# A change to a kernel

A Trainium2 kernel in raw Bass. Each change is traced through the code before it is run; then its result is given, and at the end why.

## The inputs

From the reference program:

~~~python
kernel_name = 'mk_gnn_preln_d4_gnn_r8_20fe96'
~~~

The reference program's inputs, by name, type and shape:

~~~text
x: float32 [6250, 128]
src: int32 [106250]
dst: int32 [106250]
L0_gnn_mlp_w1: float32 [256, 64]
L0_gnn_mlp_b1: float32 [64]
L0_gnn_mlp_w2: float32 [64, 1]
L0_gnn_mlp_b2: float32 [1]
L0_gnn_conv_w: float32 [128, 128]
L0_gnn_conv_b: float32 [128]
L1_gnn_W1: float32 [128, 256]
L1_gnn_b1: float32 [256]
L1_gnn_W2: float32 [256, 128]
L1_gnn_b2: float32 [128]
L2_gnn_Wm1: float32 [128, 256]
L2_gnn_bm1: float32 [256]
L2_gnn_Wm2: float32 [256, 128]
L2_gnn_bm2: float32 [128]
L2_gnn_Wn1: float32 [256, 256]
L2_gnn_bn1: float32 [256]
L2_gnn_Wn2: float32 [256, 128]
L2_gnn_bn2: float32 [128]
L3_gnn_W0: float32 [128, 128]
L3_gnn_b0: float32 [128]
L3_gnn_W1: float32 [128, 128]
L3_gnn_b1: float32 [128]
L3_gnn_W2: float32 [128, 128]
L3_gnn_b2: float32 [128]
~~~

## The kernel

This version passes the check below. Parts that the changes do not touch are left out, as marked.

~~~python
import concourse.bass as bass
from concourse import mybir
from contextlib import ExitStack
P = 128
N = 6250
E = 106250
D = 128
MH = 64
HID = 256
EPS = 1e-5
WIN_SHIFT = 7
NW = -(-N // P)
# ... lines 13 to 16 left out
T = -(-E // P)
TC = -(-T // P)
TPAD = TC * P
STEPS = T + NW - 1
S = 4
RING = 6
HELD = 8
SUMS = 4
LOW = 3
KEYS = 4
GROUPS = -(-STEPS // S)
KPAD = TPAD
FAR = 1 << 20
PARTS = 3
# ... lines 31 to 37 stand in the diff
RUNS = -(-E // RUN)
SLOTS = RUNS - 1
RA = RUNS // S
COLS = RUNS * RUN_TILES
SCATTERS = COLS // S
EARLY = GROUPS * 2 // 3
DUMP = (1 << SRC_BITS) - 1
HALVES = ((0, 25), (25, DB))
# ... lines 46 to 53 stand in the diff
def pipeline(count, stages):
    for at in range(count + max(lag for lag, _ in stages)):
        for lag, stage in stages:
# ... lines 57 to 60 left out
        self.eng, self.sem, self.n = eng, sem, 0
# ... lines 62 to 66 left out
def build(nc, a, out):
    f32, i32, bf16, f16 = mybir.dt.float32, mybir.dt.int32, mybir.dt.bfloat16, mybir.dt.float16
    ALU, ACT, AX = mybir.AluOpType, mybir.ActivationFunctionType, mybir.AxisListType
    ENG = mybir.EngineType
    table = nc.dram_tensor("table", (NB * P, MH + D), f32, kind="Internal").ap()
    h_rows = nc.dram_tensor("h_rows", (GROUPS, P, S * D), f32, kind="Internal").ap()
    low_list = nc.dram_tensor("low_list", (KPAD, P), bf16, kind="Internal").ap()
    edge_list = [nc.dram_tensor(n, (TPAD, P), i32, kind="Internal").ap() for n in ("src_list", "dst_list")]
    key_list = nc.dram_tensor("key_list", (KPAD, P), f32, kind="Internal").ap()
    adj = nc.dram_tensor("adj", (BLOCKS * P << ROW_BITS, 1), f16, kind="Internal").ap()
    adj_rows = adj.rearrange("(w p r) o -> w p (r o)", p=P, r=1 << ROW_BITS)
    with ExitStack() as ctx, ExitStack() as early:
        def sb(name, shape, dt=f32, at=ctx):
            return at.enter_context(nc.sbuf_tensor(name, shape, dt))
        def sem(name):
            return ctx.enter_context(nc.semaphore(name))
        x = sb("x", [P, NB, D])
# ... lines 84 to 89 stand in the diff
        deg_ok = sb("deg_ok", [P, 2, NB])
        ident = sb("ident", [P, P])
        chunk = sb("chunk", [P, CB, D])
# ... lines 93 to 109 left out
        src_of = sb("src_of", [P, KPAD], i32, early)
        local_dst = sb("local_dst", [P, KPAD], f32, early)
        window_of = sb("window_of", [P, KPAD], i32, early)
        weight = sb("weight", [P, KPAD], f32, early)
        tile_of = sb("tile_of", [P, TC], i32, early)
        h = sb("h", [P, NB, D], f32, early)
        dst_mlp = sb("dst_mlp", [P, NB, PARTS, MH], bf16, early)
        key = sb("key", [P, KPAD], f32, early)
        key_row = sb("key_row", [P, KEYS, S, P], f32, early)
        chunk_of = sb("chunk_of", [P, KPAD], f32, early)
        chunk_iota = sb("chunk_iota", [P, PARTS, DB], f32, early)
        inv_parts = sb("inv_parts", [P, PARTS, DB], bf16, early)
# ... lines 122 to 124 left out
        keep = sb("keep", [P, 2, S], i32, early)
        dumped = sb("dumped", [P, 2, S], i32, early)
        dump = sb("dump", [P, S], i32, early)
        carry_p = sb("carry_p", [P, 1], f32, early)
        dump_f = sb("dump_f", [P, S], f32, early)
        pad = sb("pad", [P, 2], i32, early)
        first_weight = sb("first_weight", [P, P], f32, early)
        window_iota = sb("window_iota", [P, P], f32, early)
        window_iota_b = sb("window_iota_b", [P, P], bf16, early)
# ... lines 134 to 139 stand in the diff
        last_step = sb("last_step", [P, TC], f32, early)
        tile_iota = sb("tile_iota", [P, TC], f32, early)
        new_weight = sb("new_weight", [P, 2, S], f32, early)
        rest = sb("rest", [P, 2, S], f32, early)
        weight_parts = sb("weight_parts", [P, 2, S, PARTS + 1], bf16, early)
# ... lines 145 to 148 left out
        with ExitStack() as first:
            step_iota = sb("step_iota", [P, KPAD], f32, first)
            window_f = sb("window_f", [P, KPAD], f32, first)
            rows_n = sb("rows_n", [P, 2, TC, P], f32, first)
            src_nat = sb("src_nat", [P, KPAD], f32, first)
# ... lines 154 to 159 stand in the diff
        low_i = src_i.rearrange("p (c j) -> p c j", c=TC)
        low_b = rows_n[:, 1, :, :].rearrange("p c j -> p (c j)").bitcast(bf16)[:, 0:TC * P].rearrange("p (c j) -> p c j", c=TC)
        key_rows = src_nat[:, :].rearrange("p (c j) -> p c j", c=TC)
        with ExitStack() as turned:
            rows = sb("rows", [P, RING, S, D], f32, turned)
# ... lines 165 to 167 left out
            inv_all = sb("inv_all", [P, S, PARTS, DB], f32, turned)
# ... lines 169 to 178 left out
        halves = sb("halves", [P, AR, HALF_C, P], f16)
        parts = [sb(f"parts{k}", [P, NB, PARTS, D], bf16) for k in range(2)]
        spare_parts = sb("spare_parts", [P, PARTS, D], bf16)
        summed_f = sb("summed_f", [P, D])
        source = sb("source", [P, 2, D])
# ... lines 184 to 191 left out
        zero16 = slot_of[:, :, :].rearrange("p w j -> p (w j)").bitcast(f16)
        rows_i = h.ap().rearrange("p b d -> p (b d)").bitcast(i32)[:, 0:2 * TC * P].rearrange(
            "p (e c j) -> p e c j", e=2, c=TC)
        reached = acc.ap().rearrange("p b d -> p (b d)")[:, 0:TC * KPAD].rearrange("p (c k) -> p c k", c=TC)
        rows_f = acc.ap().rearrange("p b d -> p (b d)")[:, 0:2 * TC * P].rearrange("p (e c j) -> p e c j", e=2, c=TC)
        ps = ctx.enter_context(nc.psum_tensor("ps", [P, 4096], f32))
        BANK = 512
        products = ps[:, 0:SUMS * BANK].rearrange("p (r s d) -> p r s d", r=SUMS, s=S)
        ps_onehot_t = ps[:, 0:2 * BANK].bitcast(bf16).rearrange("p (r n) -> p r n", r=2)[:, :, 0:S * P].rearrange(
            "p r (s e) -> p r s e", s=S)
        ps_mlp = ps[:, 4 * BANK:6 * BANK].rearrange("p (r s m) -> p r s m", r=2, m=MH)
        ps_deg = ps[:, 6 * BANK:6 * BANK + NW * (PARTS + 1)]
        ps_inv = ps[:, 4 * BANK:8 * BANK].rearrange("p (r h n) -> p r h n", r=2, h=2)[:, :, :, 0:S // 2 * PARTS * DB].rearrange(
            "p r h (s t c) -> p r h s t c", s=S // 2, t=PARTS)
        ps_t = ps[:, 0:CN]
        ps_out = ps[:, 2 * BANK:2 * BANK + CN].rearrange("p (b d) -> p b d", b=CB)
        ps_tile_halves = ps[:, 0:2 * BANK].rearrange("p (h k) -> p h k", h=2)[:, :, 0:KPAD // 2]
        ps_tile_t = ps[:, 2 * BANK:2 * BANK + TC]
        ps_edges = ps[:, 3 * BANK:3 * BANK + 2 * TC * P].rearrange("p (e k) -> p e k", e=2)
        ps_changes = ps[:, 3 * BANK:5 * BANK].rearrange("p (h k) -> p h k", h=2)[:, :, 0:KPAD // 2]
# ... lines 212 to 217 stand in the diff
        ps_up = ps[:, 4 * BANK:4 * BANK + 2 * D].rearrange("p (h d) -> p h d", h=2)
        ps_down = ps[:, 5 * BANK:5 * BANK + D]
        def signals(name):
# ... lines 221 to 235 left out
        GCN1 = dict(kind="gcn1", up=w_up["L1_gnn_W1"], up_b=b_col["L1_gnn_b1"], down=w_down["L1_gnn_W2"])
        MESSAGE = dict(kind="message", up=w_up["L2_gnn_Wm1"], up_b=b_col["L2_gnn_bm1"], down=w_down["L2_gnn_Wm2"])
        UPDATE = dict(kind="update", up=w_up2, up_b=b_col["L2_gnn_bn1"], down=w_down["L2_gnn_Wn2"])
        GCN3A = dict(kind="gcn3", conv=w_conv["L3_gnn_W0"], b=b_row["L3_gnn_b0"])
        GCN3B = dict(kind="gcn3", conv=w_conv["L3_gnn_W1"], b=b_row["L3_gnn_b1"])
        GCN3C = dict(kind="last", conv=w_conv["L3_gnn_W2"], b=b_row["L3_gnn_b2"])
        LAYER = [GCN1, MESSAGE, UPDATE, GCN3A, GCN3B, GCN3C]
# ... lines 243 to 257 left out
        low_set = sem("low_set")
        low_stored = sem("low_stored")
        inverses_split = sem("inverses_split")
# ... lines 261 to 266 stand in the diff
        nat_changes = sem("nat_changes")
        changed_set = sem("changed_set")
        runs_counted = sem("runs_counted")
# ... lines 270 to 278 left out
        scattered = [sem(f"scattered{s}") for s in range(S)]
# ... lines 280 to 301 left out
        half_in = [sem(f"half_in{j}") for j in range(AR)]
        half_used = sem("half_used")
        merged = sem("merged")
        reduced = sem("reduced")
        spare_set = sem("spare_set")
# ... lines 307 to 313 left out
        tabled = sem("tabled")
# ... lines 315 to 323 left out
        def counted(p, g):
            first, many = (0, EARLY) if p == 0 else (EARLY, SCATTERS - EARLY)
            return range(first + many * g // GROUPS, first + many * (g + 1) // GROUPS)
# ... lines 327 to 331 left out
        def windows(g, engine):
            at = window_of[0:1, bass.ds(g * S, S)]
# ... lines 334 to 343 stand in the diff
        def _(sp):
            full = (TC - 1) * P
# ... lines 346 to 348 left out
            for e, name in enumerate(("src", "dst")):
                sp.dma_start(rows_i[:, e, 0:TC - 1, :],
                             a[name][0:full * P].rearrange("(c p j) -> p c j", p=P, j=P)).then_inc(rows_in, 16)
            sp.wait_ge(pads_set, 2)
            for e, name in enumerate(("src", "dst")):
                sp.dma_start(rows_i[0:rest_rows, e, TC - 1, :],
                             a[name][full * P:(full + rest_rows) * P].rearrange("(p j) -> p j", j=P)).then_inc(rows_in, 16)
                sp.dma_start(rows_i[rest_rows:rest_rows + 1, e, TC - 1, 0:E % P],
# ... lines 357 to 375 left out
            for g in range(GROUPS):
                rows_gathered(sp, g)
                sp.dma_start(h_rows[g].rearrange("p (s d) -> p s d", s=S), rows_0[:, g % RING, :, MH:MH + D]).then_inc(rows_kept[g % RING], 16)
                for n in counted(0, g + 3) if g + 3 < GROUPS else ():
                    load_keys(sp, n)
                if g % 4 == 0 and g // 4 < BLOCKS:
                    sp.dma_start(adj_rows[g // 4, :, 0:DB * P], zero16).then_inc(zeroed, 16)
                if g == 2:
                    sp.dma_start(adj_rows[0, :, DUMP * P:(DUMP + 1) * P], zero16[:, 0:P]).then_inc(zeroed, 16)
            for j in range(RING):
                sp.wait_ge(rows_kept[j], 16 * len(range(j, GROUPS, RING)))
            sp.wait_ge(inverses_split, 1)
            for g in range(GROUPS):
                after(sp, low_turned, g - LOW + 1)
                sp.dma_start(low_row[:, g % LOW, :], low_list[g * S:(g + 1) * S, :].rearrange("s e -> (s e)").partition_broadcast(P)
# ... lines 391 to 414 stand in the diff
            sp.wait_ge(MLP["stored"], 32 * NC)
            sp.wait_ge(low_stored, 16)
# ... lines 417 to 419 left out
        def _(pool):
            nc.gpsimd.iota(step_iota[:, :], [[1, KPAD]], base=0, channel_multiplier=0,
                           allow_small_or_imprecise_dtypes=True).then_inc(iotas, 1)
            nc.gpsimd.iota(tile_iota[:, :], [[P, TC]], base=0, channel_multiplier=1,
# ... lines 424 to 426 left out
            nc.gpsimd.memset(ones[:, :], 1.0).then_inc(iotas, 1)
            pool.wait_ge(iotas, 4)
            nc.gpsimd.affine_select(out=ident[:, :], in_=ones[:, :], compare_op=ALU.is_equal, fill=0.0, base=0,
                                    pattern=[[-1, P]], channel_multiplier=1).then_inc(iotas, 1)
            nc.gpsimd.affine_select(out=upto[:, :], in_=ones[:, :], compare_op=ALU.is_ge, fill=0.0, base=0,
                                    pattern=[[1, P]], channel_multiplier=-1).then_inc(iotas, 1)
            nc.gpsimd.affine_select(out=first_weight[:, :], in_=ones[:, :], compare_op=ALU.is_ge, fill=512.0, base=0,
# ... lines 434 to 442 left out
            nc.gpsimd.iota(dump[:, :], [[1, S]], base=DUMP * P, channel_multiplier=1 << ROW_BITS).then_inc(iotas, 1)
# ... lines 444 to 452 left out
            for e in range(2):
                for c in range(TC):
# ... lines 455 to 463 left out
            def scatter(g):
                pool.wait_ge(deduped, g + 1)
                for s in range(S):
                    k = g * S + s
                    after(pool, scattered[s], 16 * g)
                    nc.gpsimd.indirect_dma_start(out=adj[:, :], out_offset=bass.IndirectOffsetOnAxis(ap=place[:, k:k + 1], axis=0),
                                                 in_=count16[:, k:k + 1], in_offset=None, compute_op=ALU.add).then_inc(scattered[s], 16)
            pool.wait_ge(MLP["stored"], 32 * NC)
            for g in range(GROUPS):
                gather(g)
# ... lines 474 to 479 stand in the diff
            loads += [(w[:, :], a[n][:, :]) for n, w in list(w_conv.items()) + list(w_up.items())]
            loads += [(w[:, :, :], a[n].rearrange("(h p) d -> p h d", p=P)) for n, w in list(w_down.items()) + [("L2_gnn_Wn1", w_up2)]]
# ... lines 482 to 520 left out
            act.wait_ge(inverses, PARTS)
# ... lines 522 to 527 left out
            def take_root():
                roots[0] += 1
                act.wait_ge(d_var, roots[0])
                nc.scalar.activation(rstd_d[:, :], rstd_d[:, :], ACT.Sqrt).then_inc(d_root, 1)
            def copy_source(q, w):
                n = q * DB + w
                act.wait_ge(d_turned, n + 1)
                after(act, d_upped if "up" in LAYER[q] else d_multiplied, uppings(q) + w if "up" in LAYER[q] else n)
                if LAYER[q]["kind"] == "message":
                    nc.scalar.activation(source_t[:, 0, :], ps_turn[:, 0, :], ACT.Relu).then_inc(d_turned_sb, 1)
                elif LAYER[q]["kind"] == "update":
# ... lines 539 to 541 left out
            def relu_hidden(q, w):
                if "up" in LAYER[q]:
                    act.wait_ge(d_upped, uppings(q) + w + 1)
                    after(act, d_multiplied, q * DB + w)
                    for half in range(2):
                        last = nc.scalar.activation(hidden[:, half, :], ps_up[:, half, :], ACT.Relu,
                                                    bias=LAYER[q]["up_b"][:, half:half + 1])
                    last.then_inc(d_upped_sb, 1)
# ... lines 550 to 567 stand in the diff
            pe.wait_ge(iotas, 15)
            pe.wait_ge(reached_set, 1)
            for k0 in range(0, KPAD, KPAD // 2):
                for c in range(TC):
                    nc.tensor.matmul(ps_tile_halves[:, k0 // (KPAD // 2), :], ones[:, :], reached[:, c, k0:k0 + KPAD // 2],
                                     start=(c == 0), stop=(c == TC - 1))
            for k in range(TC):
                for c in range(TC):
# ... lines 576 to 581 stand in the diff
                    last = nc.tensor.transpose(ps_edges[:, e, c * P:(c + 1) * P], rows_n[:, e, c, :], ident[:, :])
            last.then_inc(nat_turned, 1)
            pe.wait_ge(nat_set, 1)
            ends = dst_nat[:, RUN_TILES - 1:RUN_TILES - 1 + RUN_TILES * SLOTS:RUN_TILES]
            for k in range(2):
                nc.tensor.matmul(ps_changes[:, k, :], shift[:, :], dst_nat[:, k * (KPAD // 2):(k + 1) * (KPAD // 2)], start=True, stop=True)
            nc.tensor.matmul(ps_carry_b, ident[:, P - 1:P].to_broadcast([P, P]), ends, start=True, stop=True)
            nc.tensor.matmul(ps_carry_p[0:SLOTS, :], ends, ident[:, P - 1:P], start=True, stop=True).then_inc(nat_changes, 1)
            pe.wait_ge(changed_set, 1)
            for k in range(2):
                last = nc.tensor.matmul(ps_runs[:, k, :], upto[:, :], changed[:, k * (KPAD // 2):(k + 1) * (KPAD // 2)], start=True, stop=True)
            last.then_inc(runs_counted, 1)
            pe.wait_ge(keys_set, 1)
            for c in range(TC):
# ... lines 596 to 598 left out
            for e in range(2):
                for c in range(TC):
# ... lines 601 to 650 left out
            def sum_rows(g):
                pe.wait_ge(onehots, GROUPS + g + 1)
# ... lines 653 to 665 left out
            pipeline(GROUPS, [(4, sum_degrees), (1, dst_half), (0, turn_onehots)])
            add_no_degrees(False)
            pe.wait_ge(inverses_split, 1)
            pipeline(GROUPS, [(0, spread_inverses), (2, sum_rows)])
# ... lines 670 to 699 stand in the diff
                    pe.wait_ge(sourced, (q - (q > LAYER.index(UPDATE))) * DB + w + 1)
                    nc.tensor.transpose(ps_turn[:, 0, :], source[:, 0, :], ident[:, :]).then_inc(d_turned, 1)
            def up(q, w):
                one = LAYER[q]
                if "up" in one:
                    pe.wait_ge(d_turned_sb, q * DB + w + 1)
                    after(pe, d_upped_sb, uppings(q) + w)
                    sources = 2 if one["kind"] == "update" else 1
                    for half in range(2):
                        for n in range(sources):
                            by = one["up"][:, n, half * P:(half + 1) * P] if sources > 1 else one["up"][:, half * P:(half + 1) * P]
                            last = nc.tensor.matmul(ps_up[:, half, :], by, source_t[:, n, :], start=(n == 0), stop=(n == sources - 1))
                    last.then_inc(d_upped, 1)
            def down(q, w):
                one = LAYER[q]
                after(pe, d_taken, q * DB + w)
                if "up" in one:
                    pe.wait_ge(d_upped_sb, uppings(q) + w + 1)
                    for half in range(2):
                        last = nc.tensor.matmul(ps_down, hidden[:, half, :], one["down"][:, half, :], start=(half == 0), stop=(half == 1))
                else:
                    pe.wait_ge(d_turned_sb, q * DB + w + 1)
                    last = nc.tensor.matmul(ps_down, source_t[:, 0, :], one["conv"][:, :], start=True, stop=True)
# ... lines 723 to 749 stand in the diff
        def _(dve):
            made = [0]
            def link(instruction):
                made[0] += 1
                instruction.then_inc(prep, 1)
                dve.wait_ge(prep, made[0])
            nc.vector.memset(rows_i[:, 0, TC - 1, :], 0).then_inc(pads_set, 1)
            nc.vector.memset(rows_i[:, 1, TC - 1, :], FAR).then_inc(pads_set, 1)
            nc.vector.memset(x[:, N // P:NB, :], 0.0).then_inc(x_pad_set, 1)
            nc.vector.memset(deg[:, :, :], 0.0)
            nc.vector.memset(key[:, COLS:KPAD], 0.0)
            nc.vector.memset(place[:, COLS:KPAD], 0)
            link(nc.vector.memset(weight_parts[:, :, :, :], 1.0))
            dve.wait_ge(rows_in, 16 * 6)
            nc.vector.tensor_copy(rows_n[:, :, :, :], rows_i[:, :, :, :]).then_inc(rows_n_set, 1)
            link(nc.vector.tensor_scalar(last_window_i[:, :], rows_i[:, 1, :, P - 1], WIN_SHIFT, None, ALU.arith_shift_right))
            link(nc.vector.tensor_copy(last_window[:, :], last_window_i[:, :]))
            dve.wait_ge(iotas, 15)
            link(nc.vector.scalar_tensor_tensor(last_step[:, :], last_window[:, :], float(NW - 1), tile_iota[:, :],
                                                ALU.min, ALU.add))
# ... lines 770 to 775 stand in the diff
                                         step_iota[:, :].rearrange("p (h k) -> p h k", h=2), ps_tile_halves, ALU.subtract))
            nc.vector.tensor_copy(window_of[:, :], window_f[:, :])
            dve.wait_ge(nat_turned, 1)
# ... lines 779 to 781 left out
            nc.vector.tensor_scalar(changed[:, :].rearrange("p (h k) -> p h k", h=2), ps_changes, 0.0, None,
                                    ALU.not_equal).then_inc(changed_set, 1)
            of_runs = dst_nat[:, RUN_TILES:COLS].rearrange("p (n t) -> p n t", t=RUN_TILES)
# ... lines 785 to 790 stand in the diff
            nc.vector.tensor_copy(src_i[:, :], src_nat[:, :])
            link(nc.vector.tensor_copy(dst_i[:, :], dst_nat[:, :]))
            nc.vector.tensor_scalar(pad[:, :], dst_i[:, E // P:E // P + 2], 19, None, ALU.arith_shift_right)
            link(nc.vector.tensor_scalar(place_n[:, :], dst_i[:, :], DUMP * P, ROW_BITS, ALU.bitwise_and, ALU.logical_shift_left))
            link(nc.vector.scalar_tensor_tensor(dst_i[:, :], dst_i[:, :], P - 1, place_n[:, :], ALU.bitwise_and, ALU.bitwise_or))
            link(nc.vector.tensor_scalar(place_n[:, :], src_i[:, :], P - 1, ROW_BITS, ALU.bitwise_and, ALU.logical_shift_left))
            nc.vector.tensor_tensor(dst_i[:, :], dst_i[:, :], place_n[:, :], ALU.bitwise_or)
            link(nc.vector.tensor_scalar(src_i[:, :], src_i[:, :], DUMP * P, None, ALU.bitwise_and))
            def by_tile(t):
                return t[:, 0:COLS].rearrange("p (a i r) -> p a i r", i=S, r=RUN_TILES)
            def by_group(t):
                return t[:, 0:COLS].rearrange("p (a r i) -> p a i r", i=S, r=RUN_TILES)
            for half in range(0, RA, 7):
                last = nc.vector.tensor_tensor(by_group(place)[:, half:min(half + 7, RA)], by_tile(dst_i)[:, half:min(half + 7, RA)],
                                               by_tile(src_i)[:, half:min(half + 7, RA)], ALU.bitwise_or)
            link(last)
            for k in range(2):
                at = COLS - 1 - (1 - k) * S
                last = nc.vector.copy_predicated(place[:, at:at + 1], pad[:, k:k + 1], dump[:, S - 1:S])
            link(last)
# ... lines 811 to 816 left out
            dve.wait_ge(steps_in, 16 * 2 * TC)
# ... lines 818 to 822 left out
            nc.vector.scalar_tensor_tensor(local_dst[:, :], window_f[:, :], -float(P), ps_edges[:, 1, :],
                                           ALU.mult, ALU.add).then_inc(steps_set, 1)
# ... lines 825 to 835 left out
            def normalize(p, i, own, into):
# ... lines 837 to 846 left out
                nc.vector.tensor_scalar(rstd[:, :], moments[:, :, 1], EPS, None, ALU.add).then_inc(p["variances"], 1)
# ... lines 848 to 870 left out
            def mlp_post(i, own):
                after(dve, MLP["stored"], i * 32)
                nc.vector.tensor_tensor(src_mlp[:, :, :], ps_out[:, :, 0:MH], row(b_mlp1, MH), ALU.add).then_inc(MLP["written"], 1)
# ... lines 874 to 910 left out
            def add_halves(g):
# ... lines 912 to 914 left out
                nc.vector.tensor_tensor(pre[:, g % 2], ps_mlp[:, g % 2, 0:S, :], rows_0[:, g % RING, :, 0:MH], ALU.add).then_inc(e_pre, 1)
            def reduce_logits(g):
                dve.wait_ge(e_gelu, g + 1)
                nc.vector.tensor_tensor(scaled[:, g % 2], gelu[:, g % 2], w_mlp2[:, :].unsqueeze(1).to_broadcast([P, S, MH]),
                                        ALU.mult).then_inc(e_scaled, 1)
                dve.wait_ge(e_scaled, g + 1)
                after(dve, e_tanh, g - 1)
                nc.vector.tensor_reduce(logit[:, g % 2], scaled[:, g % 2], AX.X, ALU.add).then_inc(e_logit, 1)
            def write_weights(g):
                dve.wait_ge(e_tanh, g + 1)
                now, left, split = new_weight[:, g % 2], rest[:, g % 2], weight_parts[:, g % 2]
                nc.vector.tensor_scalar(now, tanh_half[:, g % 2], 0.5, 0.5, ALU.mult, ALU.add).then_inc(splitting, 1)
# ... lines 927 to 940 left out
            for part in range(1, PARTS):
                nc.vector.tensor_tensor(deg[:, :, 0], deg[:, :, 0], deg[:, :, part], ALU.add).then_inc(inverses, 1)
# ... lines 943 to 945 left out
            nc.vector.tensor_scalar(dinv[:, :, :], both, 1.0, 1e-30, ALU.add, ALU.max).then_inc(inverses, 1)
            dve.wait_ge(degree_roots, 1)
            nc.vector.reciprocal(dinv[:, :, :], dinv[:, :, :]).then_inc(inverses, 1)
            dve.wait_ge(inverses, PARTS + 1)
            nc.vector.tensor_tensor(dinv[:, :, :], dinv[:, :, :], deg_ok[:, :, :], ALU.mult).then_inc(inverses, 1)
            dve.wait_ge(inverses, PARTS + 2)
# ... lines 952 to 961 left out
            def pick(g):
# ... lines 963 to 971 left out
                nc.vector.tensor_tensor(norm[:, j, :], inv_src[:, j, :], weight[:, g * S:(g + 1) * S], ALU.mult).then_inc(picked, 1)
                dve.wait_ge(picked, g + 1)
            def weigh_and_add(g):
                behind = g - SUMS + 2
                if behind >= 0:
                    window = windows(behind, ENG.DVE)
                    dve.wait_ge(summed, GROUPS + behind + 1)
                if g < GROUPS:
                    after(dve, summed, GROUPS + g - SUMS + 1 if g >= SUMS else 0)
                for s in range(S):
                    if behind >= 0:
                        after(dve, added, behind * S + s)
                        to = acc[:, bass.ds(window[s], 1), :].rearrange("p o d -> p (o d)")
                        nc.vector.tensor_tensor(to, to, products[:, behind % SUMS, s, :], ALU.add).then_inc(added, 1)
# ... lines 986 to 1000 left out
            dve.wait_ge(added, GROUPS * S)
            dve.wait_ge(zeroed, 16 * (BLOCKS + 1))
# ... lines 1003 to 1005 left out
            def conv0_pre(i, own):
                after(dve, CONV0["turned"], i)
                nc.vector.tensor_tensor(chunk[:, :, :], some(acc, i), inverse(0, i), ALU.mult).then_inc(CONV0["fed"], 1)
            def conv0_post(i, own):
# ... lines 1010 to 1015 left out
                to = [parts[0][:, bass.ds(i * CB, CB), part, :] for part in range(PARTS)]
                nc.vector.tensor_tensor(some(acc, i), table_f[:, :, :], inverse(1, i), ALU.mult)
# ... lines 1018 to 1031 left out
            def normalize_block(w, into):
                step(nc.vector.bn_stats(stats_d[:, :], x[:, w, :]))
                step(nc.vector.bn_aggr(moments_d[:, :], stats_d[:, :]))
                nc.vector.tensor_scalar(rstd_d[:, :], moments_d[:, 1:2], EPS, None, ALU.add).then_inc(d_var, 1)
                roots[0] += 1
# ... lines 1037 to 1064 stand in the diff
                    step(nc.vector.scalar_tensor_tensor(x[:, w, :], norm_d[:, :], 0.0, x[:, w, :], ALU.max, ALU.add))
                    normalize_block(w, source[:, 0, :]).then_inc(sourced, 1)
                    dve.wait_ge(sourced, DB + w + 1)
                    step(nc.vector.tensor_scalar(acc[:, w, :], source[:, 0, :], 0.0, None, ALU.max))
                else:
                    nc.vector.scalar_tensor_tensor(source[:, 0, :], summed_f[:, :], inv, acc[:, w, :], ALU.mult, ALU.add).then_inc(sourced, 1)
            def set_table(q, w):
                one = LAYER[q]
                kind = one["kind"]
                n = q * DB + w
                dve.wait_ge(d_multiplied, n + 1)
                inv = dinv[:, 1, w:w + 1]
                def taken(instruction):
                    instruction.then_inc(d_taken, 1)
                    dve.wait_ge(d_taken, n + 1)
                if kind == "gcn1":
                    taken(nc.vector.tensor_scalar(table_d[:, :], ps_down, inv, None, ALU.mult))
                elif kind == "message":
                    taken(nc.vector.tensor_tensor(table_d[:, :], ps_down, b_row["L2_gnn_bm2"][:, :], ALU.add))
                elif kind == "update":
                    taken(nc.vector.tensor_tensor(x[:, w, :], x[:, w, :], ps_down, ALU.add))
                    step(nc.vector.tensor_tensor(x[:, w, :], x[:, w, :], b_row["L2_gnn_bn2"][:, :], ALU.add))
                    step(nc.vector.tensor_tensor(x[:, w, :], x[:, w, :], acc[:, w, :], ALU.add))
                    step(normalize_block(w, norm_d[:, :]))
                    step(nc.vector.tensor_scalar(table_d[:, :], norm_d[:, :], 0.0, inv, ALU.max, ALU.mult))
                elif kind == "gcn3":
                    taken(nc.vector.tensor_tensor(norm_d[:, :], ps_down, one["b"][:, :], ALU.add))
                    step(nc.vector.tensor_scalar(table_d[:, :], norm_d[:, :], 0.0, inv, ALU.max, ALU.mult))
                else:
                    taken(nc.vector.tensor_tensor(x[:, w, :], x[:, w, :], ps_down, ALU.add))
                    nc.vector.tensor_tensor(x[:, w, :], x[:, w, :], one["b"][:, :], ALU.add).then_inc(out_set, 1)
                    return
# ... lines 1097 to 1112 stand in the diff
    import concourse.bacc as bacc
    from concourse.bass_utils import run_bass_kernel_spmd as run
    nc = bacc.Bacc("TRN2", target_bir_lowering=False, num_devices=1)
    arrays = {name: np.ascontiguousarray(v) for name, v in inputs.items()}
    aps = {name: nc.dram_tensor(f"in_{name}", v.shape, mybir.dt.from_np(v.dtype), kind="ExternalInput").ap()
           for name, v in arrays.items()}
    out = nc.dram_tensor("out", (N, D), mybir.dt.float32, kind="ExternalOutput").ap()
# ... lines 1120 to 1122 left out
~~~

## The check

Each version is built for the chip and then run in the instruction-level simulator with its race detector on. The run must end, and the outputs must be finite and agree with the reference within bounds. A version can fail by a data race, a semaphore race, a deadlock, NaN or inf, wrong values, a read of memory that it has not written, or a refusal by the build. The simulator fills memory that was never written with NaN and refuses most reads of bytes that still belong to an earlier tile.

## Change 1, to the kernel above

~~~diff
--- before.py
+++ after.py
@@ -31,7 +31,7 @@
 assert KPAD >= GROUPS * S and 1 << WIN_SHIFT == P
 DB = -(-N // P)
 SPARE = DB
-BLOCKS = DB + 1
+BLOCKS = DB + 2
 ROW_BITS, SRC_BITS = 13, 6
 RUN = 2048
 RUN_TILES = RUN // P
@@ -46,8 +46,13 @@
 HALF_C = 25
 AR = 5
 LAYERS = 6
+SETS = ((0, 36), (36, DB))
+UNITS = [(0, w) for n, (w0, w1) in enumerate(SETS) for w in [SPARE + n, *range(w0, w1)]]
+UNITS += [(q, w) for q in range(1, LAYERS) for w in [SPARE, *range(DB)]]
+FIRST = {q: UNITS.index((q, SPARE)) for q in range(LAYERS)}
+BATCH_SHIFT = 6
 SEGS = ((0, 17), (17, 34), (34, DB))
-assert RUNS % S == 0 and SLOTS <= P and DB <= DUMP and GROUPS * S <= KPAD and COLS <= KPAD
+assert 1 << BATCH_SHIFT == S * RUN_TILES and RUNS % S == 0 and SLOTS <= P and DB <= DUMP and GROUPS * S <= KPAD and COLS <= KPAD
 def after(eng, sem, value):
     if value > 0:
         eng.wait_ge(sem, value)
@@ -84,6 +89,7 @@
         acc = sb("acc", [P, NB, D])
         slot_of = sb("slot_of", [P, DB, P], bf16)
         place = sb("place", [P, KPAD], i32)
+        needed = sb("needed", [P, 1], i32)
         count16 = sb("count16", [P, KPAD], f16)
         deg = sb("deg", [P, NB, PARTS + 1])
         dinv = sb("dinv", [P, 2, NB])
@@ -134,6 +140,7 @@
         ident_b = sb("ident_b", [P, P], bf16, early)
         ones = sb("ones", [P, P], f32, early)
         shift = sb("shift", [P, P], f32, early)
+        in_first = sb("in_first", [P, TC + 1], f32, early)
         upto = sb("upto", [P, P], bf16, early)
         last_window_i = sb("last_window_i", [P, TC], i32, early)
         last_window = sb("last_window", [P, TC], f32, early)
@@ -154,6 +161,7 @@
             dst_nat = sb("dst_nat", [P, KPAD], f32, first)
             changed = sb("changed", [P, KPAD], bf16, first)
             carried = sb("carried", [P, SLOTS * RUN_TILES], f32, first)
+            late = sb("late", [P, SLOTS], f32, first)
             spare_row = sb("spare_row", [P, SLOTS, RUN_TILES], f32, first)
             place_n = sb("place_n", [P, KPAD], i32, first)
         src_i, dst_i = (rows_n[:, e, :, :].rearrange("p c j -> p (c j)").bitcast(i32) for e in range(2))
@@ -212,6 +220,7 @@
         ps_runs = ps[:, 5 * BANK:7 * BANK].rearrange("p (h k) -> p h k", h=2)[:, :, 0:KPAD // 2]
         ps_keys = ps[:, 3 * BANK:3 * BANK + KPAD]
         ps_carry_b = ps[:, 7 * BANK:7 * BANK + SLOTS]
+        ps_needed = ps[:, 7 * BANK + P + 1:7 * BANK + P + 2]
         ps_carry_p = ps[:, 7 * BANK + P:7 * BANK + P + 1]
         ps_sum = [ps[:, k * BANK:k * BANK + PARTS * D] for k in range(3)]
         ps_turn = ps[:, 3 * BANK:3 * BANK + 2 * D].rearrange("p (n d) -> p n d", n=2)
@@ -261,6 +270,10 @@
         passed = sem("passed")
         inverses = sem("inverses")
         degree_roots = sem("degree_roots")
+        in_first_set = sem("in_first_set")
+        combined = sem("combined")
+        needed_counted = sem("needed_counted")
+        needed_set = sem("needed_set")
         rows_n_set = sem("rows_n_set")
         nat_turned = sem("nat_turned")
         nat_set = sem("nat_set")
@@ -334,10 +347,15 @@
             return nc.values_load_multi_w_load_instructions(
                 at, engines=[engine], min_val=0, max_val=NW - 1,
                 skip_runtime_bounds_check_because="a step's window is at most the last one, as the merge path has it")[1]
-        def position(q, k):
-            return q * BLOCKS + k
-        def half_number(q, k, half):
-            return 2 * position(q, 0) + (2 * half + k if k < 2 else 2 * k + half)
+        def half_number(u, half):
+            q, w = UNITS[u]
+            k = u - FIRST[q]
+            return 2 * FIRST[q] + 2 * half + k if q > 0 and k < 2 else 2 * u + half
+        SECOND_SPARE = [half_number(UNITS.index((0, SPARE + 1)), half) for half in range(2)]
+        def spares(u):
+            return sum(w >= SPARE for _, w in UNITS[:u + 1])
+        def block_of(u):
+            return UNITS[u] if 0 <= u < len(UNITS) and UNITS[u][1] < SPARE else None
         def uppings(q):
             return sum(DB for one in LAYER[:q] if "up" in one)
         @block.sync
@@ -391,24 +409,31 @@
                              ).then_inc(low_in[g % LOW], 16)
                 after(sp, summed, GROUPS + g - RING + 1 if g >= RING else 0)
                 sp.dma_start(rows[:, g % RING, :, :].rearrange("p s d -> p (s d)"), h_rows[g]).then_inc(rows_back[g % RING], 16)
-            for s in range(S):
-                sp.wait_ge(scattered[s], 16 * SCATTERS)
             sp.wait_ge(added, GROUPS * S)
-            for n in range(LAYERS * BLOCKS * 2):
-                q, k = n // (2 * BLOCKS), n % (2 * BLOCKS) // 2
-                half = n % 2
-                if k < 2:
-                    k, half = half, k
-                w = SPARE if k == 0 else k - 1
+            halves_in = sorted((half_number(u, half), u, half) for u in range(len(UNITS)) for half in range(2))
+            for n, u, half in halves_in:
+                q, w = UNITS[u]
+                if (q, w, half) == (0, SPARE + 1, 0):
+                    for s in range(S):
+                        sp.wait_ge(scattered[s], 16 * SCATTERS)
+                elif (q, w, half) == (0, SPARE, 0):
+                    sp.wait_ge(needed_set, 1)
+                    at_least = sp.value_load(needed[0:1, 0:1], min_val=16 * RUN_TILES, max_val=16 * SCATTERS)
+                    for s in range(S):
+                        sp.wait_ge(scattered[s], at_least)
                 c0, c1 = HALVES[half]
                 after(sp, half_used, n - AR + 1)
+                if n - AR in SECOND_SPARE:
+                    sp.wait_ge(combined, 16 * (SECOND_SPARE.index(n - AR) + 1))
+                if (q, w) == (1, SPARE):
+                    sp.wait_ge(combined, 16 * 2)
                 sp.dma_start(halves[:, n % AR, 0:c1 - c0, :].rearrange("p c j -> p (c j)"),
                              adj_rows[w, :, c0 * P:c1 * P]).then_inc(half_in[n % AR], 16)
-                if q == LAYERS - 1 and half == 1 and k >= 6:
-                    b = k - 6
+                if q == LAYERS - 1 and half == 1 and 5 <= w < DB:
+                    b = w - 5
                     sp.wait_ge(out_set, b + 1)
                     sp.dma_start(out[b * P:(b + 1) * P, :], x[:, b, :]).then_inc(out_stored, 16)
-            for b in range(BLOCKS - 6, DB):
+            for b in range(DB - 5, DB):
                 sp.wait_ge(out_set, b + 1)
                 rows_here = min(P, N - b * P)
                 sp.dma_start(out[b * P:b * P + rows_here, :], x[0:rows_here, b, :]).then_inc(out_stored, 16)
@@ -474,6 +499,13 @@
             pool.wait_ge(zeroed, 16 * (BLOCKS + 1))
             for g in range(SCATTERS):
                 scatter(g)
+            pool.wait_ge(half_used, 2)
+            for half, n in enumerate(SECOND_SPARE):
+                c0, c1 = HALVES[half]
+                pool.wait_ge(half_in[n % AR], 16 * (n // AR + 1))
+                nc.gpsimd.dma_start(adj_rows[SPARE, :, c0 * P:c1 * P].rearrange("p (r j) -> p r j", r=2),
+                                    halves[:, n % AR, 0:c1 - c0, :].rearrange("p c j -> p (c j)").rearrange("p (r j) -> p r j", r=2),
+                                    accum_op=ALU.add).then_inc(combined, 16)
         @block.scalar
         def _(act):
             loads = [(w_mlp_cat[:, 0:MH], a["L0_gnn_mlp_w1"][0:D, :]), (w_mlp_cat[:, MH:2 * MH], a["L0_gnn_mlp_w1"][D:2 * D, :])]
@@ -550,18 +582,14 @@
             def behind(q, w):
                 copy_source(q, w)
                 relu_hidden(q, w)
-            for q in range(LAYERS):
-                for k in range(BLOCKS):
-                    if k == 0 and q > 0:
-                        behind(q - 1, DB - 1)
-                        if LAYER[q - 1]["kind"] == "update":
-                            take_root()
-                    elif k > 1:
-                        behind(q, k - 2)
-                    if k > 0 and LAYER[q]["kind"] == "message":
+            for u in range(len(UNITS)):
+                before = block_of(u - 1)
+                if before:
+                    behind(*before)
+                    if LAYER[before[0]]["kind"] == "update":
                         take_root()
-                    if k > 1 and LAYER[q]["kind"] == "update":
-                        take_root()
+                if block_of(u) and LAYER[UNITS[u][0]]["kind"] == "message":
+                    take_root()
             behind(LAYERS - 1, DB - 1)
         @block.tensor
         def _(pe):
@@ -576,6 +604,8 @@
                     last = nc.tensor.matmul(ps_tile_t[:, k:k + 1], reached[:, c, k * P:(k + 1) * P], ones[:, 0:1],
                                             start=(c == 0), stop=(c == TC - 1))
             last.then_inc(tiles_counted, 1)
+            pe.wait_ge(in_first_set, 1)
+            nc.tensor.matmul(ps_needed, ones[:, :], in_first[:, TC:TC + 1], start=True, stop=True).then_inc(needed_counted, 1)
             pe.wait_ge(rows_n_set, 1)
             for e in range(2):
                 for c in range(TC):
@@ -670,30 +700,30 @@
             pe.wait_ge(added, GROUPS * S)
             dense(CONV0)
             pe.wait_ge(CONV0["written"], NC)
-            def add_sources(q, k, c0, c1):
-                s = position(q, k)
+            def add_sources(u, c0, c1):
+                q, w = UNITS[u]
                 for c in range(c0, c1):
-                    n = half_number(q, k, int(c >= HALF_C))
+                    n = half_number(u, int(c >= HALF_C))
                     if c in (0, HALF_C):
                         pe.wait_ge(half_in[n % AR], 16 * (n // AR + 1))
                     if c == 0:
-                        after(pe, reduced, s - 2)
-                    if k == 0 and c == DB - 2:
-                        after(pe, tabled, q * DB - 1)
-                    last = nc.tensor.matmul(ps_sum[s % 3], halves[:, n % AR, c - HALF_C * (c >= HALF_C), :],
+                        after(pe, reduced, u - 2)
+                    if q > 0 and w == SPARE and c == DB - 2:
+                        pe.wait_ge(tabled, q * DB - 1)
+                    last = nc.tensor.matmul(ps_sum[u % 3], halves[:, n % AR, c - HALF_C * (c >= HALF_C), :],
                                             parts[q % 2][:, c, :, :].rearrange("p t d -> p (t d)"),
-                                            start=(c == 0), stop=(k == 0 and c == DB - 1))
+                                            start=(c == 0), stop=(w >= SPARE and c == DB - 1))
                     if c in (HALF_C - 1, DB - 1):
                         last.then_inc(half_used, 1)
-            def add_spare(q, k):
-                pe.wait_ge(spare_set, q + 1)
-                nc.tensor.matmul(ps_sum[position(q, k) % 3], slot_of[:, k - 1, :], spare_parts[:, :, :].rearrange("p t d -> p (t d)"),
+            def add_spare(u):
+                pe.wait_ge(spare_set, spares(u))
+                nc.tensor.matmul(ps_sum[u % 3], slot_of[:, UNITS[u][1], :], spare_parts[:, :, :].rearrange("p t d -> p (t d)"),
                                  start=False, stop=True).then_inc(merged, 1)
             def turn_source(q, w):
                 n = q * DB + w
                 after(pe, d_turned_sb, n)
                 if LAYER[q]["kind"] == "update":
-                    pe.wait_ge(reduced, position(q, w + 1) + 1)
+                    pe.wait_ge(reduced, UNITS.index((q, w)) + 1)
                     nc.tensor.transpose(ps_turn[:, 0, :], acc[:, w, :], ident[:, :])
                     nc.tensor.transpose(ps_turn[:, 1, :], source[:, 1, :], ident[:, :]).then_inc(d_turned, 1)
                 else:
@@ -723,27 +753,27 @@
                 last.then_inc(d_multiplied, 1)
             def behind(q, w, stage):
                 (turn_source, up, down)[stage](q, w)
-            for q in range(LAYERS):
-                for k in range(BLOCKS):
-                    one = (q, k - 2) if k > 1 else (q - 1, DB - 1) if k == 0 and q > 0 else None
-                    older = (q, k - 3) if k > 2 else (q - 1, DB - 2 + k) if k < 2 and q > 0 else None
-                    for third, (c0, c1) in enumerate(SEGS):
-                        add_sources(q, k, c0, c1 if k > 0 else min(c1, DB - 1))
-                        if older and third == 0 and LAYER[older[0]]["kind"] == "message":
-                            down(*older)
-                        if one:
-                            late = LAYER[one[0]]["kind"] == "message"
-                            if third == late:
-                                turn_source(*one)
-                            if third == 1 + late:
-                                up(*one)
-                            if third == 2 and not late:
-                                down(*one)
-                        if k == 1 and third == 1:
-                            after(pe, tabled, q * DB)
-                            add_sources(q, 0, DB - 1, DB)
-                    if k > 0:
-                        add_spare(q, k)
+            for u in range(len(UNITS)):
+                q, w = UNITS[u]
+                split_spare = q > 0 and w == SPARE
+                one, older = block_of(u - 1), block_of(u - 2)
+                for third, (c0, c1) in enumerate(SEGS):
+                    add_sources(u, c0, min(c1, DB - 1) if split_spare else c1)
+                    if older and third == 0 and LAYER[older[0]]["kind"] == "message":
+                        down(*older)
+                    if one:
+                        late = LAYER[one[0]]["kind"] == "message"
+                        if third == late:
+                            turn_source(*one)
+                        if third == 1 + late:
+                            up(*one)
+                        if third == 2 and not late:
+                            down(*one)
+                    if q > 0 and u == FIRST[q] + 1 and third == 1:
+                        pe.wait_ge(tabled, q * DB)
+                        add_sources(FIRST[q], DB - 1, DB)
+                if w < SPARE:
+                    add_spare(u)
             turn_source(LAYERS - 1, DB - 1)
             down(LAYERS - 1, DB - 1)
         @block.vector
@@ -770,6 +800,13 @@
             for c in range(TC):
                 last = nc.vector.tensor_scalar(reached[:, c, :], step_iota[:, :], last_step[:, c:c + 1], None, ALU.is_gt)
             last.then_inc(reached_set, 1)
+            link(nc.vector.tensor_scalar(in_first[:, 0:TC], last_window[:, :], float(SETS[0][1]), None, ALU.is_lt))
+            nc.vector.tensor_reduce(in_first[:, TC:TC + 1], in_first[:, 0:TC], AX.X, ALU.add).then_inc(in_first_set, 1)
+            dve.wait_ge(needed_counted, 1)
+            link(nc.vector.tensor_copy(needed[:, :], ps_needed))
+            link(nc.vector.tensor_scalar(needed[:, :], needed[:, :], BATCH_SHIFT, None, ALU.arith_shift_right))
+            link(nc.vector.tensor_scalar(needed[:, :], needed[:, :], float(16 * RUN_TILES), float(16 * RUN_TILES), ALU.mult, ALU.add))
+            nc.vector.tensor_scalar(needed[:, :], needed[:, :], 16 * SCATTERS, None, ALU.min).then_inc(needed_set, 1)
             dve.wait_ge(tiles_counted, 1)
             nc.vector.tensor_copy(tile_of[:, :], ps_tile_t).then_inc(tile_of_set, 1)
             link(nc.vector.tensor_tensor(window_f[:, :].rearrange("p (h k) -> p h k", h=2),
@@ -785,6 +822,8 @@
             in_runs = carried[:, :].rearrange("p (n t) -> p n t", t=RUN_TILES)
             nc.vector.tensor_copy(carry_p[0:SLOTS, :], ps_carry_p[0:SLOTS, :])
             nc.vector.tensor_tensor(in_runs, of_runs, ps_carry_b.unsqueeze(2).to_broadcast([P, SLOTS, RUN_TILES]), ALU.is_equal)
+            link(nc.vector.tensor_scalar(late[:, :], ps_carry_b, float(P * SETS[0][1]), float(P), ALU.is_ge, ALU.mult))
+            link(nc.vector.tensor_tensor(spare_row[:, :, :], spare_row[:, :, :], late[:, :].unsqueeze(2).to_broadcast([P, SLOTS, RUN_TILES]), ALU.add))
             link(nc.vector.tensor_tensor(spare_row[:, :, :], spare_row[:, :, :], of_runs, ALU.subtract))
             link(nc.vector.tensor_tensor(spare_row[:, :, :], spare_row[:, :, :], in_runs, ALU.mult))
             link(nc.vector.tensor_tensor(of_runs, of_runs, spare_row[:, :, :], ALU.add))
@@ -1037,28 +1076,28 @@
                 dve.wait_ge(d_root, roots[0])
                 step(nc.vector.reciprocal(rstd_d[:, :], rstd_d[:, :]))
                 return nc.vector.tensor_scalar(into, x[:, w, :], moments_d[:, 0:1], rstd_d[:, 0:1], ALU.subtract, ALU.mult)
-            def reduce_sum(q, k, into):
-                s = position(q, k)
-                nc.vector.tensor_reduce(into, ps_sum[s % 3].rearrange("p (t d) -> p d t", t=PARTS), AX.X, ALU.add).then_inc(reduced, 1)
-                dve.wait_ge(reduced, s + 1)
+            def reduce_sum(u, into):
+                nc.vector.tensor_reduce(into, ps_sum[u % 3].rearrange("p (t d) -> p d t", t=PARTS), AX.X, ALU.add).then_inc(reduced, 1)
+                dve.wait_ge(reduced, u + 1)
             def split(table, to, signal):
                 step(nc.vector.tensor_copy(to[:, 0, :], table))
                 step(nc.vector.tensor_tensor(left_d[:, :], table, to[:, 0, :], ALU.subtract))
                 step(nc.vector.tensor_copy(to[:, 1, :], left_d[:, :]))
                 nc.vector.tensor_tensor(to[:, 2, :], left_d[:, :], to[:, 1, :], ALU.subtract).then_inc(signal, 1)
-            def take_spare(q):
-                dve.wait_ge(half_used, 2 * position(q, 0) + 3)
-                reduce_sum(q, 0, summed_f[:, :])
+            def take_spare(u):
+                dve.wait_ge(half_used, half_number(u, 1) + 1)
+                reduce_sum(u, summed_f[:, :])
                 split(summed_f[:, :], spare_parts, spare_set)
-            def take_sums(q, w):
+            def take_sums(u):
+                q, w = UNITS[u]
                 kind = LAYER[q]["kind"]
                 dve.wait_ge(merged, q * DB + w + 1)
                 after(dve, d_turned, q * DB + w)
                 inv = dinv[:, 1, w:w + 1]
                 if kind == "update":
-                    reduce_sum(q, w + 1, source[:, 1, :])
+                    reduce_sum(u, source[:, 1, :])
                     return
-                reduce_sum(q, w + 1, summed_f[:, :])
+                reduce_sum(u, summed_f[:, :])
                 if kind == "message":
                     step(nc.vector.scalar_tensor_tensor(norm_d[:, :], summed_f[:, :], inv, acc[:, w, :], ALU.mult, ALU.add))
                     step(nc.vector.tensor_tensor(norm_d[:, :], norm_d[:, :], b_row["L1_gnn_b2"][:, :], ALU.add))
@@ -1097,16 +1136,16 @@
                 if kind != "message":
                     step(nc.vector.tensor_scalar(acc[:, w, :], table_d[:, :], inv, None, ALU.mult))
                 split(table_d[:, :], parts[(q + 1) % 2][:, w], tabled)
-            for q in range(LAYERS):
-                for k in range(BLOCKS):
-                    if k == 0:
-                        if q > 0:
-                            set_table(q - 1, DB - 1)
-                        take_spare(q)
-                    else:
-                        take_sums(q, k - 1)
-                    if k > 1:
-                        set_table(q, k - 2)
+            for u in range(len(UNITS)):
+                before = block_of(u - 1)
+                if block_of(u):
+                    take_sums(u)
+                    if before:
+                        set_table(*before)
+                else:
+                    if before:
+                        set_table(*before)
+                    take_spare(u)
             set_table(LAYERS - 1, DB - 1)
 def kernel(**inputs):
     import numpy as np
~~~

### Trace

1. Hunks in order.
 - BLOCKS goes from 50 to 51.
 - SETS, UNITS, FIRST and BATCH_SHIFT are new.
 - SBUF gains `needed` (ctx), `in_first` (early) and `late` (first).
 - `ps_needed` is bank 7, column 129.
 - Four semaphores are added: in_first_set, combined, needed_counted, needed_set.
 - `half_number`, `SECOND_SPARE`, `spares` and `block_of` replace `position`.
 - The SP half loads start once `scattered` reaches a computed count, with the full wait moved to block 50.
 - Pool adds block 50 into block 49 by two accumulating DMAs.
 - The ACT, PE and DVE loops run over units.
 - PE gets one count matmul.
 - DVE computes `needed` and shifts late spare rows by 128.

2. Sizes. T=831, TC=7, GROUPS=220, RUNS=52, COLS=832, SCATTERS=208, DB=49, SPARE=49. Zeroing uses `g % 4 == 0 and g // 4 < BLOCKS`; the last block, 50, falls at g=200, below 220. The waits of 16*(BLOCKS+1) follow the constant. The largest adjacency index is below 51<<20, the tensor's length.

3. Is the computed threshold right? `in_first` counts tiles whose last window is below 36. FAR padding gives window 8192 and is not counted. With sorted destinations, edges of windows 0..35 lie in tiles 0..count. `by_group` puts tile a*64+i*16+r into scatter a*16+r, slot i, so batch a ends at scattered[s] = 256*(a+1). `needed` is (count>>6)*256+256, capped at 3328. For count=600 that is 9*256+256=2560, which covers batch 9 holding tile 600. Count 831 gives 3328. Each `scattered[s]` has one DMA in flight through `after(pool, scattered[s], 16 * g)`, so the partial count is sound.

4. Bank 7. PE writes `ps_needed` after `in_first_set`, and DVE copies it after `needed_counted`. PE next writes bank 7 (`ps_carry_b`) after `nat_set`, which DVE gives after that linked copy. `ps_edges` ends at column 3328, inside bank 6. There is no cycle either: PE gives tiles_counted before waiting for in_first_set, and DVE gives in_first_set before waiting for needed_counted. `ones` and `last_window` are written before use, and the fp32 matmul has legal operands.

5. Late spare rows. Slot n holds edges carried from run n. `late` is 128 when the carried destination is at least 4608 (window 36), so the row becomes 50*128+n. Windows below 36 still use block 49. `slot_of` selects by destination, so the q=0 split is right. The `late` local in the PE function does not hide the tensor used by the DVE function in any printed line.

6. Units. q=0 is 49, 0..35 (u=1..36), 50 (u=37), 36..48 (u=38..50). FIRST[1]=51, and later layers have 50 units each. Half numbers for q=0 are 2u+half. For q=1 the first four are 102 (spare h0), 103 (block 0 h0), 104 (spare h1), 105. PE finishes them in that order: c=24 of the spare, c=24 of block 0 in segment 1, then c=48 of the spare, then block 0's end. The cumulative `half_used` waits therefore stay true.

7. Is `spare_parts` overwritten early at u=37? `take_sums(36)` waits merged 36, after add_spare(36). Only then does DVE reach take_spare(37), which waits half_used 76. add_spare(38) waits spare_set 2. `reduced` runs one per unit, and PE waits u-2 for bank u%3. ACT and DVE orders match the old ones at layer changes, with block_of(FIRST-1) handled at FIRST and None at FIRST+1. At a layer change, `turn_source(48)` waits for take_sums(48), which DVE issues after set_table(46). Nothing stalls here.

8. Early loads against remaining scatters. Scatters still in flight hit windows from 36 up, block 50, or the dump columns from 8064 of window 0. The loads read columns 0..6271 of blocks 49 and 0..35. A carried edge with an early destination is in tile count or before. The bytes are disjoint. `halves` reuses `early` storage, with `added` kept as the guard. The lines that place the last dedupe before the last add are left out.

9. The accumulating DMAs. SECOND_SPARE is [74, 75], in slots 4 and 0. Pool waits half_used 2, so block 49's first read has landed. It then waits half_in[4]≥240, issues DMA A from slot 4, waits half_in[0]≥256 and issues DMA B from slot 0. SP waited for all scatters before load 74, so no scatter overlaps block 50 or 49. A and B write disjoint columns. Runs of 3200 and 3072 elements are cut in two, below the CCE limit of 2048. The layer 1 spare load waits combined 32, which is complete.

10. The waits on `combined` before that. Both DMAs carry `.then_inc(combined, 16)`, with no wait on combined between them. Load 79 overwrites slot 4, A's source, after `sp.wait_ge(combined, 16 * (SECOND_SPARE.index(n - AR) + 1))`, that is 16. Can B's increments help to meet 16? B needs only load 75, which SP issues right after 74 without needing A, so both can be in flight. The Trainium skill's DMA page (why a DMA increments its semaphore by 16) says the SWDGE engines each post +1 independently, and that two in-flight DMAs sharing one semaphore let the later one fill the earlier one's count.

11. Does another wait order A before load 79? `after(sp, half_used, 75)` covers only PE's read of slot 4. half_in orders the loads, not Pool's DMA. Being on one queue is no substitute: the same page (two DMAs through the same engine) says they are not ordered in completion. For load 80 the wait is 32, the full sum, and is sound. So the wait for 16 is ambiguous. The surrounding code keeps one semaphore per ring slot (`half_in[j]`, `scattered[s]`, `rows_back`) for just this kind of intermediate wait.

12. Remaining: `needed_set` precedes SP's value_load. The out stores keep b=w-5 for 5..48 and then 44..48. Pool's scatters need only DVE's dedupe, so SP waiting for combined closes no cycle. Space growth is a few hundred bytes per partition, and the total is not printed.

13. Weighing: arithmetic, unit order and PSUM use close. The open fault is the shared `combined` semaphore, where the wait for 16 can be met by a mix of A's and B's increments, with a possible overwrite of slot 4 behind it. The forecast is a semaphore race, with some doubt whether the detector treats the Pool queue's two increments as ordered.

Verdict before the run: it fails with a semaphore race (chance of passing: 36 in 100).

### Result

The version was refused by the build.

~~~text
AssertionError: dma_start(accum_op=add): each DMA descriptor would accumulate 3200 source elements, over the DGE compute engine's limit of 2048 (NEURON_ISA_TPB_DMA_MAX_CCE_ELEMENT); on TRN2 such a descriptor aborts, hangs or returns wrong sums. Pass max_dma_last_dim=4096 (bytes) or smaller to split the rows.
  line 1159, in kernel: build(nc, aps, out)
  line 444, in build: @block.gpsimd
  line 506, in _: nc.gpsimd.dma_start(adj_rows[SPARE, :, c0 * P:c1 * P].rearrange("p (r j) -> p r j", r=2),
~~~

## Trying a fix

The message refuses the first accumulating DMA on Pool: 3200 source elements per descriptor, limit 2048. With `HALVES = ((0, 25), (25, DB))`, a partition's row has 25*128 = 3200 elements, and the other half 24*128 = 3072, also too many. The added `rearrange("p (r j) -> p r j", r=2)` only renames a contiguous row on both sides; the reported 3200 shows that its two pieces are likely joined again. Step 9 counted them as separate. A repair must bound the descriptor itself: 4096 bytes are 2048 f16 elements, and one argument in the loop serves both halves. The refusal also hides step 10's fault: both DMAs raise `combined` while load 79 waits for 16. Waiting for A's 16 before B is issued cures it without another semaphore.

~~~diff
--- before.py
+++ after.py
@@ -504,7 +504,8 @@
                 c0, c1 = HALVES[half]
                 pool.wait_ge(half_in[n % AR], 16 * (n // AR + 1))
-                nc.gpsimd.dma_start(adj_rows[SPARE, :, c0 * P:c1 * P].rearrange("p (r j) -> p r j", r=2),
-                                    halves[:, n % AR, 0:c1 - c0, :].rearrange("p c j -> p (c j)").rearrange("p (r j) -> p r j", r=2),
-                                    accum_op=ALU.add).then_inc(combined, 16)
+                after(pool, combined, 16 * half)
+                nc.gpsimd.dma_start(adj_rows[SPARE, :, c0 * P:c1 * P],
+                                    halves[:, n % AR, 0:c1 - c0, :].rearrange("p c j -> p (c j)"),
+                                    accum_op=ALU.add, max_dma_last_dim=4096).then_inc(combined, 16)
         @block.scalar
         def _(act):
~~~

Rows of 6400 and 6144 bytes are now split at no more than 4096 bytes, so no descriptor should pass 2048 elements. B's increments follow A's full 16, and A needs only load 74, so the new wait closes no cycle. The split makes more descriptors. The scalar, tensor and vector blocks come after the refused line and are still unbuilt, and the early loads beside remaining scatters are untested; a pass is somewhat likelier than not. Chance of passing: 66 in 100.

The patched version passed the check.

The run confirms that the build accepts the patched call and that the rest of the check passes; the patched version was not run on a chip. Its `max_dma_last_dim=4096` cures the descriptor fault. No run tested the added wait alone, and it gives up the overlap of A and B. "A needs only load 74" is false: `pool.wait_ge(half_used, 2)` also precedes A, and unit 0 meets it.

## Why change 1 failed

The case turns on the limit that one descriptor of an accumulating DMA may carry, which the Trainium skill's DMA page also gives as the CCE maximum element count on trn2. It binds the run that one descriptor moves: the build counted 3200 elements here, although the last dimension of both views has 1600. Before the change, the printed accumulating DMAs were the scatters, whose source `count16[:, k:k + 1]` is one element per partition.

On a chip. The build refuses this version, so no program exists and nothing reaches a chip.

The trace in hindsight. Step 9 went wrong: "Runs of 3200 and 3072 elements are cut in two, below the CCE limit of 2048." It found the right limit and the right call, but did not ask whether a view with `r=2` leaves a gap between the pieces. It leaves none on either side, and no byte limit was passed.

Steps 10 and 11 named a separate weakness. B's increments were ordered neither after SP's wait for 16 nor after the increments of A that this wait counts, which is the case in which a shared count races. In the patched version `after(pool, combined, 16 * half)` orders B after all of A's 16. No run had the old wait beside a legal descriptor, so whether the check would have flagged it is not shown. Step 10's "B needs only load 75" is false: Pool also waits for `half_used` and for load 74, and issues A, before it reaches B. The weakness stands, since B does not wait for A's increments. Step 12's "Pool's scatters need only DVE's dedupe" is false too: `pool.wait_ge(zeroed, 16 * (BLOCKS + 1))` also precedes them. SP issues those zeroing DMAs before it waits for `combined`, so they close no cycle. The refusal came at the build, before the forecast race could appear.

To carry over. When a change adds an accumulating DMA, count the elements of each contiguous run on both sides, ignoring a rearrange that splits a run without leaving a gap, and, where the run that one descriptor moves has more than 2048, look for an explicit split such as `max_dma_last_dim` that keeps each descriptor within 2048 elements.
